# A change to a kernel

A Trainium2 kernel in raw Bass. Each change is traced through the code before it is run; then its result is given, and at the end why.

## The inputs

From the reference program:

~~~python
kernel_name = 'mk_conv_preact_d2_conv_nchw64_ce596e'
_drawn_inputs = setup_inputs
def setup_inputs(seed: int = 0):
    np.random.seed(seed)
    _w = jnp.asarray
    def _rec_inputs():
        import jax
        import jax.numpy as jnp
        _gk = jax.random.key(seed)
        x = 1.508e-05 + 1 * jax.random.normal(jax.random.fold_in(_gk, 1), (16, 64, 256, 256), jnp.float32)
        return x
    x = _rec_inputs()
    def _L0_conv_setup():
        import jax, jax.numpy as jnp
        import numpy as np
        from jax import lax
        EPS = 1e-08
        def _depthwise_sobel(x):
            c = x.shape[1]
            kx = jnp.array([[-1.0, 0.0, 1.0], [-2.0, 0.0, 2.0], [-1.0, 0.0, 1.0]], dtype=x.dtype)
            ky = jnp.array([[1.0, 2.0, 1.0], [0.0, 0.0, 0.0], [-1.0, -2.0, -1.0]], dtype=x.dtype)
            wx = jnp.tile(kx[None, None], (c, 1, 1, 1))
            wy = jnp.tile(ky[None, None], (c, 1, 1, 1))
            dn = lax.conv_dimension_numbers(x.shape, wx.shape, ('NCHW', 'OIHW', 'NCHW'))
            gx = lax.conv_general_dilated(x, wx, window_strides=(1, 1), padding='SAME', dimension_numbers=dn, feature_group_count=c)
            gy = lax.conv_general_dilated(x, wy, window_strides=(1, 1), padding='SAME', dimension_numbers=dn, feature_group_count=c)
            return jnp.sqrt(gx * gx + gy * gy + EPS)
        key = jax.random.key(seed)
        x = jax.random.normal(key, (16, 64, 256, 256), dtype=jnp.float32)
        return {'x': x}
    _L0_conv_all = _L0_conv_setup()
    _L0_conv_in = {k: v for k, v in _L0_conv_all.items() if k in ()}
    del _L0_conv_all
    def _L1_conv_setup():
        import jax, jax.numpy as jnp
        import numpy as np
        NC = 64
        B, H, W = (32, 128, 128)
        key = jax.random.key(seed)
        kx, = jax.random.split(key, 1)
        x = jax.random.normal(kx, (B, NC, H, W), dtype=jnp.float32)
        exp_param = jnp.eye(NC, dtype=jnp.float32)[:, :, None, None]
        bias = jnp.zeros((NC, 1, 1), dtype=jnp.float32)
        return {'x': x, 'exp_param': exp_param, 'bias': bias}
    _L1_conv_all = _L1_conv_setup()
    _L1_conv_in = {k: v for k, v in _L1_conv_all.items() if k in ('exp_param', 'bias', )}
    del _L1_conv_all
    return {
        "x": x,
        "L1_conv_exp_param": _L1_conv_in["exp_param"],
        "L1_conv_bias": _L1_conv_in["bias"],
    }
def setup_inputs(seed=0):
    import zlib
    import numpy as np
    out = dict(_drawn_inputs(seed))
    spreads = {'L1_conv_bias': (0.0, 0.419)}
    factors = {}
    for name, (base, spread) in spreads.items():
        noise = np.random.default_rng([zlib.crc32(name.encode()), seed]).standard_normal(out[name].shape)
        drawn = base * np.exp(spread * noise) if base else spread * noise
        out[name] = jnp.asarray(drawn.astype(out[name].dtype))
    for name, factor in factors.items():
        out[name] = (out[name] * factor).astype(out[name].dtype)
    return out
~~~

## The kernel

This version passes the check below.

~~~python
from contextlib import ExitStack
import concourse.bass as bass
from concourse import mybir
F32 = mybir.dt.float32
ALU = mybir.AluOpType
ACT = mybir.ActivationFunctionType
P = 128
ROWS = 4
BANK = 512
STAT = 6
GN_EPS = 1e-5
SOBEL_EPS = 1e-8
LOG_SHIFT = 0.1
def build(nc, x, exp_param, bias, eye, neg_eye, group_mean, out):
    IMAGES, C, H, W = x.shape
    HALF = H // 2
    N = ROWS * W
    CH = HALF // ROWS
    PAIRS = CH // 2
    GROUP = 4
    BN = N // BANK
    BROWS = BANK // W
    LATE = 12
    EARLY = CH - LATE
    BOXED = EARLY - 2
    LAG = LATE + 2
    SHARE = 192
    MINE = N - SHARE
    WARM_A, WARM_Y, WARM_B = 3, 6, 3
    assert 2 * C == P and HALF % (2 * ROWS) == 0 and BANK % W == 0 and EARLY % 4 == 0 and LATE % GROUP == 0
    x_dram = x.rearrange("b c (h r) w -> b h c (r w)", h=2)
    out_dram = out.rearrange("b c (h r) w -> b h c (r w)", h=2)
    with ExitStack() as ctx:
        def sb(name, shape):
            return ctx.enter_context(nc.sbuf_tensor(name, shape, F32))
        def ps(name):
            return [ctx.enter_context(nc.psum_tensor(f"{name}{u}", [P, N], F32)) for u in range(4)]
        def sem(name):
            return ctx.enter_context(nc.semaphore(name))
        image = sb("image", [P, (HALF + 2) * W])
        pair_sum = sb("pair_sum", [P, 2, ROWS, W + 2])
        box = sb("box", [P, 2 * ROWS, W + 1])
        work = [sb(f"work{i}", [P, N])[:] for i in range(2)]
        top_box = sb("top_box", [P, 1, W + 1])
        late = sb("late", [P, LATE * N])
        plus = sb("plus", [P, P])
        minus = sb("minus", [P, P])
        grp = sb("grp", [P, P])
        mix = sb("mix", [P, P])
        bias_sb = sb("bias_sb", [P, 1])
        eps_sobel = sb("eps_sobel", [P, 1])
        eps_gn = sb("eps_gn", [P, 1])
        shift = sb("shift", [P, 1])
        bn = sb("bn", [P, CH * BN * STAT])
        aggr = sb("aggr", [P, 2])
        gx = sb("gx", [P, 2])
        sx = sb("sx", [P, 4])
        y_sum = sb("y_sum", [P, CH])
        y_sq = sb("y_sq", [P, CH])
        ry = sb("ry", [P, 2])
        my = sb("my", [P, 2])
        gy = sb("gy", [P, 2])
        sy = sb("sy", [P, 5])
        log_var = sb("log_var", [P, 1])
        scale_y = sb("scale_y", [P, 1])
        psum = ps("psum")
        mix_psum = psum[2:]
        p_buf = logs = work
        top_pair = work[1][:, 0:W + 2].rearrange("p (r w) -> p r w", r=1)
        box_flat = box.rearrange("p r w -> p (r w)")
        pair_flat = pair_sum.rearrange("p u r w -> p u (r w)")
        exps = [pair_flat[:, u, 0:N] for u in range(2)]
        const_in = sem("const_in")
        const_set = sem("const_set")
        mix_zero = sem("mix_zero")
        halo_in = sem("halo_in")
        chunk_in = [sem("chunk_in0"), sem("chunk_in1")]
        late_loaded = sem("late_loaded")
        boxed_loaded = sem("boxed_loaded")
        boxed_in = sem("boxed_in")
        late_in = sem("late_in")
        chunk_out = [sem("chunk_out0"), sem("chunk_out1")]
        FIRST_IN = [(EARLY // GROUP + 1) // 2 * 32, EARLY // GROUP // 2 * 32]
        PAIR_IN = [EARLY // 4 * 32, (EARLY // 4 - 1) * 32]
        PAIR_OUT = CH // 4 * 32
        bn_done = sem("bn_done")
        x_stat = sem("x_stat")
        x_grouped = sem("x_grouped")
        padded = sem("padded")
        pairs_done = sem("pairs_done")
        top_done = sem("top_done")
        box_done = sem("box_done")
        carry_used = sem("carry_used")
        p_ready = sem("p_ready")
        q_ready = sem("q_ready")
        p_squared = sem("p_squared")
        q_squared = sem("q_squared")
        summed = sem("summed")
        pe_summed = sem("pe_summed")
        rooted = sem("rooted")
        y_ready = sem("y_ready")
        y_squared = sem("y_squared")
        y_stat = sem("y_stat")
        y_grouped = sem("y_grouped")
        y_scaled = sem("y_scaled")
        clamped = sem("clamped")
        logged = sem("logged")
        mixed = sem("mixed")
        exped = sem("exped")
        final = sem("final")
        dve_final = sem("dve_final")
        PADS = 5
        CONSTS = 7
        LATE_IN = LATE // 2 * 16
        LATE_LOADED = LATE // GROUP * 32
        X_STATS = 8
        Y_STATS = 7
        def rows(k, n=N, ahead=0):
            return image[:, bass.ds(k * N + (1 + ahead) * W, n)]
        def rows3(k, ahead=0):
            return rows(k, ahead=ahead).rearrange("p (r w) -> p r w", w=W)
        def first_loads():
            late = [(k, late_in, 8 * (k - EARLY)) for k in range(EARLY, CH, GROUP)]
            early = [(k, chunk_in[k // GROUP % 2], 32 * (k // GROUP // 2)) for k in range(0, EARLY, GROUP)]
            order = []
            while early or late:
                order.append(late.pop(0) if late and len(early) <= 2 * len(late) - 2 or not early else early.pop(0))
            return order
        block = ctx.enter_context(nc.Block())
        @block.sync
        def _(sp):
            def load(n, k, dst, count, signal):
                for h in range(2):
                    sp.dma_start(dst[h * C:(h + 1) * C, :],
                                 x_dram[bass.ds(n, 1), h, :, bass.ds(k * N, count * N)].rearrange("b c f -> (b c) f")
                                 ).then_inc(signal, 16)
            def place(k, count=1):
                return image[:, bass.ds(k * N + W, count * N)]
            def halos(n):
                sp.dma_start(image[C:P, 0:W],
                             x_dram[bass.ds(n, 1), 0, :, (HALF - 1) * W:HALF * W].rearrange("b c f -> (b c) f")
                             ).then_inc(halo_in, 16)
                sp.dma_start(image[0:C, (HALF + 1) * W:(HALF + 2) * W],
                             x_dram[bass.ds(n, 1), 1, :, 0:W].rearrange("b c f -> (b c) f")
                             ).then_inc(halo_in, 16)
            def store(n, pair, v):
                sp.wait_ge(final, n * CH + 2 * pair + 2)
                sp.wait_ge(dve_final, n * CH + 2 * pair + 2)
                for h in range(2):
                    sp.dma_start(out_dram[bass.ds(n, 1), h, :, bass.ds(pair * (2 * N), 2 * N)].rearrange("b c f -> (b c) f"),
                                 image[h * C:(h + 1) * C, bass.ds(pair * (2 * N) + W, 2 * N)]).then_inc(chunk_out[v], 16)
            def stored(n, quad, v):
                sp.wait_ge(chunk_out[v], n * PAIR_OUT + 32 * quad + 32)
            for k, signal, landed in first_loads():
                if landed > 0:
                    sp.wait_ge(signal, landed)
                load(0, k, place(k, GROUP), GROUP, signal)
            halos(0)
            for dst, src in ((plus[:], eye), (minus[:], neg_eye), (grp[:], group_mean)):
                sp.dma_start(dst, src).then_inc(const_in, 16)
            sp.wait_ge(mix_zero, 1)
            for h in range(2):
                sp.dma_start(mix[h * C:(h + 1) * C, h * C:(h + 1) * C],
                             exp_param.rearrange("i j a b -> i (j a b)")).then_inc(const_in, 16)
                sp.dma_start(bias_sb[h * C:(h + 1) * C, :],
                             bias.rearrange("c a b -> c (a b)")).then_inc(const_in, 16)
            with sp.Fori(0, IMAGES - 1) as n:
                sp.wait_ge(late_in, n * LATE_IN + LATE_IN)
                for g in range(LATE // GROUP):
                    load(n + 1, EARLY + g * GROUP, late[:, g * GROUP * N:(g + 1) * GROUP * N], GROUP, late_loaded)
                sp.wait_ge(pairs_done, n * CH + CH)
                halos(n + 1)
                sp.wait_ge(q_ready, n * CH + CH)
                sp.wait_ge(p_ready, n * CH + CH)
                load(n + 1, BOXED, box_flat[:, 0:2 * N], 2, boxed_loaded)
                store(n, 0, 0)
                store(n, 1, 1)
                def replace(pair, quad, v):
                    stored(n, quad, v)
                    sp.wait_ge(chunk_in[v], n * PAIR_IN[v] + (32 * quad + FIRST_IN[v]))
                    load(n + 1, 2 * pair, place(2 * pair, 2), 2, chunk_in[v])
                    store(n, pair + 2, v)
                with sp.Fori(0, EARLY // 4 - 1) as t:
                    for v in range(2):
                        replace(2 * t + v, t, v)
                replace(EARLY // 2 - 2, EARLY // 4 - 1, 0)
                stored(n, EARLY // 4 - 1, 1)
                sp.wait_ge(boxed_loaded, n * 32 + 32)
                sp.dma_start(place(BOXED, 2), box_flat[:, 0:2 * N]).then_inc(boxed_in, 16)
                store(n, EARLY // 2 + 1, 1)
                for pair in range(EARLY // 2, PAIRS):
                    stored(n, pair // 2, pair % 2)
                    sp.wait_ge(late_loaded, n * LATE_LOADED + LATE_LOADED)
                    sp.dma_start(place(2 * pair, 2), late[:, (2 * pair - EARLY) * N:(2 * pair - EARLY + 2) * N]
                                 ).then_inc(late_in, 16)
                    if pair + 2 < PAIRS:
                        store(n, pair + 2, pair % 2)
            last = IMAGES - 1
            with sp.Fori(0, PAIRS // 2) as t:
                for v in range(2):
                    store(last, 2 * t + v, v)
            for v in range(2):
                stored(last, CH // 4 - 1, v)
        @block.gpsimd
        def _(pool):
            nc.gpsimd.memset(mix[:], 0.0).then_inc(mix_zero, 1)
            for t, v in ((eps_sobel, SOBEL_EPS), (eps_gn, GN_EPS), (shift, LOG_SHIFT)):
                nc.gpsimd.memset(t[:], v).then_inc(const_set, 1)
            def pair_rows(n, k, u):
                if not (isinstance(k, int) and k < 2):
                    pool.wait_ge(box_done, n * CH + k - 1)
                nc.gpsimd.tensor_tensor(pair_sum[:, u, :, 1:W + 1], rows3(k), rows3(k, ahead=1),
                                        ALU.add).then_inc(pairs_done, 1)
            def finish(n, k, u):
                pool.wait_ge(exped, n * CH + k + 1)
                nc.gpsimd.tensor_tensor(rows(k, MINE), exps[u][:, 0:MINE], rows(k, MINE), ALU.add).then_inc(final, 1)
            def rest_of_pairs(n):
                with pool.Fori(0, EARLY // 2 - 2) as t:
                    for u in range(2):
                        pair_rows(n, 2 * t + 2 + u, u)
                pair_rows(n, EARLY - 2, 0)
                pool.wait_ge(late_in, n * LATE_IN + LATE_IN)
                pair_rows(n, EARLY - 1, 1)
                with pool.Fori(0, LATE // 2 - 1) as t:
                    for u in range(2):
                        pair_rows(n, 2 * t + EARLY + u, u)
                pair_rows(n, CH - 2, 0)
                pool.wait_ge(padded, n * PADS + PADS)
                pool.wait_ge(halo_in, n * 32 + 32)
                pair_rows(n, CH - 1, 1)
            pool.wait_ge(bn_done, CH)
            pair_rows(0, 0, 0)
            pair_rows(0, 1, 1)
            with pool.Fori(0, IMAGES - 1) as n:
                rest_of_pairs(n)
                with pool.Fori(0, PAIRS - 1) as t:
                    for u in range(2):
                        finish(n, 2 * t + u, u)
                pool.wait_ge(bn_done, n * CH + CH + LAG + 3)
                finish(n, CH - 2, 0)
                pool.wait_ge(final, n * CH + CH - 1)
                pool.wait_ge(dve_final, n * CH + CH - 1)
                pair_rows(n + 1, 0, 0)
                finish(n, CH - 1, 1)
                pool.wait_ge(final, n * CH + CH)
                pool.wait_ge(dve_final, n * CH + CH)
                pair_rows(n + 1, 1, 1)
            rest_of_pairs(IMAGES - 1)
            with pool.Fori(0, PAIRS) as t:
                for u in range(2):
                    finish(IMAGES - 1, 2 * t + u, u)
        @block.vector
        def _(dve):
            v = nc.vector
            def chunk_stats(k, tile, at):
                for b in range(BN):
                    i = v.bn_stats(bn[:, bass.ds(k * (BN * STAT) + b * STAT, STAT)], tile[:, bass.ds(at + b * BANK, BANK)])
                i.then_inc(bn_done, 1)
            def x_aggregate(n):
                s = n * X_STATS
                dve.wait_ge(bn_done, n * CH + CH)
                v.memset(sx[:, 2:3], 0.0)
                v.bn_aggr(aggr[:], bn[:]).then_inc(x_stat, 1)
                dve.wait_ge(x_stat, s + 1)
                v.scalar_tensor_tensor(out=aggr[:, 1:2], in0=aggr[:, 0:1], scalar=aggr[:, 0:1], in1=aggr[:, 1:2],
                                       op0=ALU.mult, op1=ALU.add).then_inc(x_stat, 1)
            def x_group(n):
                s = n * X_STATS
                dve.wait_ge(x_grouped, n + 1)
                v.tensor_copy(gx[:], psum[0][:, 0:2]).then_inc(x_stat, 1)
                dve.wait_ge(x_stat, s + 3)
                v.tensor_scalar(sx[:, 0:1], gx[:, 0:1], 2.0, None, ALU.mult).then_inc(x_stat, 1)
                v.tensor_scalar(sx[:, 1:2], gx[:, 0:1], bias_sb[:, 0:1], -1.0, ALU.add, ALU.mult)
                v.tensor_scalar(sx[:, 2:3], gx[:, 0:1], gx[:, 0:1], None, ALU.mult).then_inc(x_stat, 1)
                dve.wait_ge(x_stat, s + 5)
                v.tensor_tensor(sx[:, 2:3], gx[:, 1:2], sx[:, 2:3], ALU.subtract).then_inc(x_stat, 1)
                dve.wait_ge(x_stat, s + 6)
                v.tensor_scalar(sx[:, 3:4], sx[:, 2:3], GN_EPS, 0.5, ALU.add, ALU.mult).then_inc(x_stat, 1)
                dve.wait_ge(x_stat, s + 7)
                v.reciprocal(sx[:, 3:4], sx[:, 3:4]).then_inc(x_stat, 1)
            def top(n):
                dve.wait_ge(halo_in, n * 32 + 32)
                dve.wait_ge(padded, n * PADS + PADS - 1)
                v.tensor_tensor(top_pair[:, 0, 1:W + 1], image[:, 0:W], image[:, W:2 * W], ALU.add).then_inc(top_done, 1)
                dve.wait_ge(top_done, 2 * n + 1)
                v.tensor_tensor(top_box[:, 0], top_pair[:, 0, 0:W + 1], top_pair[:, 0, 1:W + 2],
                                ALU.add).then_inc(top_done, 1)
            def boxes(n, k, u):
                dve.wait_ge(pairs_done, n * CH + k + 1)
                if isinstance(k, int) and k == 1:
                    dve.wait_ge(padded, n * PADS + PADS)
                if not (isinstance(k, int) and k < 2):
                    dve.wait_ge(carry_used, n * CH + k)
                    dve.wait_ge(p_ready, n * CH + k)
                v.tensor_tensor(box[:, u * ROWS:(u + 1) * ROWS], pair_sum[:, u, :, 0:W + 1], pair_sum[:, u, :, 1:W + 2],
                                ALU.add).then_inc(box_done, 1)
            def p_difference(n, k, u):
                dve.wait_ge(box_done, n * CH + k + 1)
                if isinstance(k, int) and k == 0:
                    dve.wait_ge(top_done, 2 * n + 2)
                if not (isinstance(k, int) and k < 2):
                    dve.wait_ge(summed, n * CH + k - 1)
                    dve.wait_ge(pe_summed, n * CH + k - 1)
                dst = p_buf[u].rearrange("p (r w) -> p r w", w=W)
                if u == 0:
                    above = top_box if isinstance(k, int) and k == 0 else box[:, 2 * ROWS - 1:2 * ROWS]
                    v.tensor_tensor(dst[:, 0:1], above[:, :, 1:W + 1], box[:, 0:1, 0:W], ALU.subtract)
                    v.tensor_tensor(dst[:, 1:ROWS], box[:, 0:ROWS - 1, 1:W + 1], box[:, 1:ROWS, 0:W],
                                    ALU.subtract).then_inc(p_ready, 1)
                else:
                    v.tensor_tensor(dst, box[:, ROWS - 1:2 * ROWS - 1, 1:W + 1], box[:, ROWS:2 * ROWS, 0:W],
                                    ALU.subtract).then_inc(p_ready, 1)
            def add_squares(n, k, z):
                dve.wait_ge(q_squared, n * CH + k + 1)
                v.tensor_tensor(psum[z][:, 0:BANK], psum[z][:, 0:BANK], p_buf[z % 2][:, 0:BANK], ALU.add).then_inc(summed, 1)
            def add_root(n, k, z):
                dve.wait_ge(rooted, n * CH + k + 1)
                v.scalar_tensor_tensor(out=rows(k), in0=psum[z][:], scalar=bias_sb[:, 0:1], in1=rows(k), op0=ALU.add,
                                       op1=ALU.add, accum_out=y_sum[:, bass.ds(k, 1)]).then_inc(y_ready, 1)
            def phase_a(n):
                top(n)
                for k in range(4):
                    boxes(n, k, k % 2)
                    if k == 3:
                        add_root(n, 0, 0)
                    p_difference(n, k, k % 2)
                    if k > 0:
                        add_squares(n, k - 1, k - 1)
                with dve.Fori(0, CH // 4 - 1) as t:
                    for j in range(4):
                        k = 4 * t + 4 + j
                        boxes(n, k, j % 2)
                        add_root(n, k - 3, (j + 1) % 4)
                        p_difference(n, k, j % 2)
                        add_squares(n, k - 1, (j + 3) % 4)
                add_root(n, CH - 3, 1)
                add_squares(n, CH - 1, 3)
                add_root(n, CH - 2, 2)
                add_root(n, CH - 1, 3)
            def y_stats(n, between):
                s = n * Y_STATS
                dve.wait_ge(y_ready, n * CH + CH)
                v.reduce_sum(ry[:, 0:1], y_sum[:], mybir.AxisListType.X).then_inc(y_stat, 1)
                between(0)
                dve.wait_ge(y_squared, n * CH + CH)
                v.reduce_sum(ry[:, 1:2], y_sq[:], mybir.AxisListType.X).then_inc(y_stat, 1)
                dve.wait_ge(y_stat, s + 2)
                v.tensor_scalar(my[:, 0:1], ry[:, 0:1], 1.0 / (HALF * W), bias_sb[:, 0:1], ALU.mult, ALU.subtract)
                v.tensor_scalar(my[:, 1:2], ry[:, 1:2], 1.0 / (HALF * W), None, ALU.mult).then_inc(y_stat, 1)
                dve.wait_ge(y_grouped, n + 1)
                v.tensor_tensor(sy[:, 0:1], psum[0][:, 0:1], gx[:, 0:1], ALU.subtract).then_inc(y_stat, 1)
                v.tensor_copy(gy[:], psum[0][:, 0:2])
                v.tensor_scalar(sy[:, 4:5], psum[0][:, 0:1], bias_sb[:, 0:1], None, ALU.add).then_inc(y_stat, 1)
                dve.wait_ge(y_stat, s + 5)
                v.tensor_tensor(sy[:, 1:2], sy[:, 0:1], sy[:, 0:1], ALU.mult).then_inc(y_stat, 1)
                dve.wait_ge(y_stat, s + 6)
                v.tensor_tensor(sy[:, 2:3], gy[:, 1:2], sy[:, 1:2], ALU.subtract).then_inc(y_stat, 1)
            def clamp(n, k, u):
                if not (isinstance(k, int) and k < 2):
                    dve.wait_ge(mixed, n * CH + k - 1)
                v.tensor_scalar(logs[u], rows(k), sy[:, 4:5], sy[:, 4:5], ALU.max, ALU.subtract).then_inc(clamped, 1)
            def finish_share(n, k, u):
                dve.wait_ge(exped, n * CH + k + 1)
                v.tensor_tensor(rows(k, N)[:, MINE:N], exps[u][:, MINE:N], rows(k, N)[:, MINE:N], ALU.add).then_inc(dve_final, 1)
            def phase_b(n, more):
                def late_stats(j):
                    if more:
                        if j == 0:
                            dve.wait_ge(late_loaded, n * LATE_LOADED + LATE_LOADED)
                        if j == LATE:
                            dve.wait_ge(boxed_loaded, n * 32 + 32)
                        if j < LATE:
                            chunk_stats(EARLY + j, late, j * N)
                        else:
                            chunk_stats(BOXED + j - LATE, box_flat, (j - LATE) * N)
                y_stats(n, late_stats)
                clamp(n, 0, 0)
                clamp(n, 1, 1)
                late_stats(1)
                for k in range(2, LAG):
                    clamp(n, k, k % 2)
                    late_stats(k)
                    finish_share(n, k - 2, k % 2)
                def early_stats(k, quad, v, odd):
                    if more:
                        if not odd:
                            dve.wait_ge(chunk_in[v], n * PAIR_IN[v] + (32 * quad + FIRST_IN[v] + 32))
                        chunk_stats(k, image, k * N + W)
                with dve.Fori(0, (CH - LAG - 2) // 4) as t:
                    for j in range(4):
                        clamp(n, 4 * t + j + LAG, j % 2)
                        early_stats(4 * t + j, t, j // 2, j % 2)
                        finish_share(n, 4 * t + j + LAG - 2, j % 2)
                for k in range(CH - 2, CH):
                    clamp(n, k, k % 2)
                    finish_share(n, k - 2, k % 2)
                early_stats(CH - 2 - LAG, (CH - 2 - LAG) // 4, (CH - 2 - LAG) // 2 % 2, 0)
                finish_share(n, CH - 2, 0)
                early_stats(CH - 1 - LAG, (CH - 1 - LAG) // 4, (CH - 1 - LAG) // 2 % 2, 1)
                if more:
                    x_aggregate(n + 1)
                finish_share(n, CH - 1, 1)
                if more:
                    x_group(n + 1)
                    dve.wait_ge(boxed_in, n * 16 + 16)
            for first, signal, landed in first_loads():
                dve.wait_ge(signal, landed + 32)
                for k in range(first, first + GROUP):
                    chunk_stats(k, image, k * N + W)
            dve.wait_ge(const_in, 16 * CONSTS)
            x_aggregate(0)
            x_group(0)
            with dve.Fori(0, IMAGES - 1) as n:
                phase_a(n)
                phase_b(n, True)
            phase_a(IMAGES - 1)
            phase_b(IMAGES - 1, False)
        @block.scalar
        def _(act):
            a = nc.scalar
            def pad(n, first):
                act.wait_ge(x_stat, n * X_STATS + 4)
                a.copy(image[0:C, 0:W], gx[0:C, 0:1].broadcast_to([C, W])).then_inc(padded, 1)
                a.copy(image[C:P, (HALF + 1) * W:(HALF + 2) * W], gx[C:P, 0:1].broadcast_to([C, W])).then_inc(padded, 1)
                a.copy(top_pair[:, 0, 0:W + 2:W + 1], sx[:, 0:1].broadcast_to([P, 2])).then_inc(padded, 1)
                for u in range(2):
                    if not first:
                        act.wait_ge(final, n * CH - 1 + u)
                        act.wait_ge(dve_final, n * CH - 1 + u)
                    a.copy(pair_flat[:, u, 0:ROWS * (W + 2)].rearrange("p (r w) -> p r w", w=W + 2)[:, :, 0:W + 2:W + 1],
                           sx[:, 0:1].broadcast_to([P, 2 * ROWS]).rearrange("p (r c) -> p r c", c=2)).then_inc(padded, 1)
                    if u == 0:
                        a.preload_act_table_set("sqrt_and_others")
            def square_p(n, k, u):
                act.wait_ge(p_ready, n * CH + k + 1)
                a.activation(p_buf[u], p_buf[u], ACT.Square).then_inc(p_squared, 1)
            def square_q(n, k, z):
                act.wait_ge(q_ready, n * CH + k + 1)
                a.activation(psum[z][:], psum[z][:], ACT.Square).then_inc(q_squared, 1)
            def root(n, k, z):
                act.wait_ge(summed, n * CH + k + 1)
                act.wait_ge(pe_summed, n * CH + k + 1)
                a.activation(psum[z][:], psum[z][:], ACT.Sqrt, bias=eps_sobel[:, 0:1], scale=sx[:, 3:4]).then_inc(rooted, 1)
            def square_y(n, k, z):
                act.wait_ge(y_ready, n * CH + k + 1)
                a.activation(psum[z][:], rows(k), ACT.Square, bias=sx[:, 1:2],
                             accum_out=y_sq[:, bass.ds(k, 1)]).then_inc(y_squared, 1)
            def phase_a(n, first=False):
                pad(n, first)
                for k in range(4):
                    square_p(n, k, k % 2)
                    square_q(n, k, k)
                    if k == 1:
                        act.wait_ge(x_stat, n * X_STATS + X_STATS)
                    if k > 0:
                        root(n, k - 1, k - 1)
                square_y(n, 0, 0)
                with act.Fori(0, CH // 4 - 1) as t:
                    for j in range(4):
                        k = 4 * t + 4 + j
                        square_p(n, k, j % 2)
                        square_y(n, k - 3, (j + 1) % 4)
                        square_q(n, k, j)
                        root(n, k - 1, (j + 3) % 4)
                root(n, CH - 1, 3)
                for k in range(CH - 3, CH):
                    square_y(n, k, k % 4)
            def log(n, k, u):
                act.wait_ge(clamped, n * CH + k + 1)
                a.activation(logs[u], logs[u], ACT.Ln, bias=shift[:, 0:1], scale=scale_y[:, 0:1]).then_inc(logged, 1)
            def exp(n, k, u):
                act.wait_ge(mixed, n * CH + k + 1)
                if not (isinstance(k, int) and k < 2):
                    act.wait_ge(final, n * CH + k - 1)
                    act.wait_ge(dve_final, n * CH + k - 1)
                a.activation(exps[u], mix_psum[u][:], ACT.Exp).then_inc(exped, 1)
            def phase_b(n):
                a.preload_act_table_set("natural_log_exp_and_others")
                act.wait_ge(y_stat, n * Y_STATS + Y_STATS)
                a.activation(log_var[:], sy[:, 2:3], ACT.Ln, bias=eps_gn[:, 0:1]).then_inc(y_scaled, 1)
                act.wait_ge(y_scaled, 2 * n + 1)
                a.activation(scale_y[:], log_var[:], ACT.Exp, scale=-0.5).then_inc(y_scaled, 1)
                act.wait_ge(y_scaled, 2 * n + 2)
                log(n, 0, 0)
                log(n, 1, 1)
                exp(n, 0, 0)
                log(n, 2, 0)
                exp(n, 1, 1)
                log(n, 3, 1)
                exp(n, 2, 0)
                with act.Fori(0, PAIRS - 2) as t:
                    for u in range(2):
                        k = 2 * t + 4 + u
                        log(n, k, u)
                        exp(n, k - 1, 1 - u)
                exp(n, CH - 1, 1)
            act.wait_ge(const_set, 3)
            phase_a(0, True)
            phase_b(0)
            with act.Fori(1, IMAGES) as n:
                phase_a(n)
                phase_b(n)
        @block.tensor
        def _(pe):
            def q_difference(n, k, z):
                pe.wait_ge(box_done, n * CH + k + 1)
                if isinstance(k, int) and k == 0:
                    pe.wait_ge(top_done, 2 * n + 2)
                if not (isinstance(k, int) and k < 4):
                    pe.wait_ge(y_squared, n * CH + k - 3)
                for bank in range(BN):
                    dst = psum[z][:, bank * BANK:(bank + 1) * BANK]
                    r = z % 2 * ROWS + bank * BROWS
                    nc.tensor.matmul(dst, plus[:], box[:, r:r + BROWS, 1:W + 1], start=True, stop=False)
                    if r == 0:
                        above = top_box[:, 0] if isinstance(k, int) and k == 0 else box[:, 2 * ROWS - 1]
                        nc.tensor.matmul(dst[:, 0:W], minus[:], above[:, 0:W], start=False, stop=False)
                        i = nc.tensor.matmul(dst[:, W:BANK], minus[:], box[:, 0:BROWS - 1, 0:W], start=False, stop=True)
                    else:
                        i = nc.tensor.matmul(dst, minus[:], box[:, r - 1:r - 1 + BROWS, 0:W], start=False, stop=True)
                    if bank == 0:
                        i.then_inc(carry_used, 1)
                i.then_inc(q_ready, 1)
            def sum_squares(n, k, z):
                pe.wait_ge(q_squared, n * CH + k + 1)
                for bank in range(1, BN):
                    columns = slice(bank * BANK, (bank + 1) * BANK)
                    i = nc.tensor.matmul(psum[z][:, columns], plus[:], p_buf[z % 2][:, columns], start=False, stop=True,
                                         skip_group_check=True)
                i.then_inc(pe_summed, 1)
            def warm(count, z):
                for _ in range(count):
                    nc.tensor.matmul(psum[z][:, 0:BANK], plus[:], image[:, W:W + BANK], start=True, stop=True)
            def group(src, signal):
                nc.tensor.matmul(psum[0][:, 0:2], grp[:], src[:], start=True, stop=True).then_inc(signal, 1)
            def mix_channels(n, k, u):
                pe.wait_ge(logged, n * CH + k + 1)
                if not (isinstance(k, int) and k < 2):
                    pe.wait_ge(exped, n * CH + k - 1)
                for b in range(BN):
                    i = nc.tensor.matmul(mix_psum[u][:, b * BANK:(b + 1) * BANK], mix[:], logs[u][:, b * BANK:(b + 1) * BANK],
                                         start=True, stop=True)
                i.then_inc(mixed, 1)
            pe.wait_ge(const_in, 16 * CONSTS)
            with pe.Fori(0, IMAGES) as n:
                pe.wait_ge(x_stat, n * X_STATS + 2)
                group(aggr, x_grouped)
                warm(WARM_A, 1)
                q_difference(n, 0, 0)
                for k in range(1, 4):
                    q_difference(n, k, k)
                    sum_squares(n, k - 1, k - 1)
                with pe.Fori(0, CH // 4 - 1) as t:
                    for j in range(4):
                        k = 4 * t + 4 + j
                        q_difference(n, k, j)
                        sum_squares(n, k - 1, (j + 3) % 4)
                sum_squares(n, CH - 1, 3)
                pe.wait_ge(y_squared, n * CH + CH - 3)
                warm(WARM_Y, 0)
                pe.wait_ge(y_stat, n * Y_STATS + 3)
                group(my, y_grouped)
                warm(WARM_B, 1)
                mix_channels(n, 0, 0)
                mix_channels(n, 1, 1)
                with pe.Fori(0, PAIRS - 1) as t:
                    for u in range(2):
                        mix_channels(n, 2 * t + 2 + u, u)
def kernel(x, L1_conv_exp_param, L1_conv_bias):
    import numpy as np
    import concourse.bacc as bacc
    from concourse.bass_utils import run_bass_kernel_spmd
    nc = bacc.Bacc("TRN2", target_bir_lowering=False, num_devices=1)
    part = np.arange(P)
    channel = part % (P // 2)
    eye = np.eye(P, dtype=np.float32)
    same_group = (channel[:, None] // 2 == channel[None, :] // 2).astype(np.float32) / 4
    arrays = {
        "x": np.ascontiguousarray(x),
        "exp_param": np.ascontiguousarray(L1_conv_exp_param),
        "bias": np.ascontiguousarray(L1_conv_bias),
        "eye": eye,
        "neg_eye": -eye,
        "group_mean": same_group,
    }
    aps = [nc.dram_tensor(k, a.shape, mybir.dt.from_np(a.dtype), kind="ExternalInput").ap() for k, a in arrays.items()]
    out = nc.dram_tensor("out", x.shape, F32, kind="ExternalOutput").ap()
    build(nc, *aps, out)
    r = run_bass_kernel_spmd(nc, [arrays], core_ids=[0])
    return r.results[0]["out"]
~~~

## The check

Each version is built for the chip and then run in the instruction-level simulator with its race detector on. The run must end, and the outputs must be finite and agree with the reference within bounds. A version can fail by a data race, a semaphore race, a deadlock, NaN or inf, wrong values, a read of memory that it has not written, or a refusal by the build. The simulator fills memory that was never written with NaN and refuses most reads of bytes that still belong to an earlier tile.

## Change 1, to the kernel above

~~~diff
--- before.py
+++ after.py
@@ -113,6 +113,7 @@
         CONSTS = 7
         LATE_IN = LATE // 2 * 16
         LATE_LOADED = LATE // GROUP * 32
+        PE_SUMS = CH - 1
         X_STATS = 8
         Y_STATS = 7
         def rows(k, n=N, ahead=0):
@@ -300,7 +301,7 @@
                     dve.wait_ge(top_done, 2 * n + 2)
                 if not (isinstance(k, int) and k < 2):
                     dve.wait_ge(summed, n * CH + k - 1)
-                    dve.wait_ge(pe_summed, n * CH + k - 1)
+                    dve.wait_ge(pe_summed, n * PE_SUMS + k - 1)
                 dst = p_buf[u].rearrange("p (r w) -> p r w", w=W)
                 if u == 0:
                     above = top_box if isinstance(k, int) and k == 0 else box[:, 2 * ROWS - 1:2 * ROWS]
@@ -310,29 +311,34 @@
                 else:
                     v.tensor_tensor(dst, box[:, ROWS - 1:2 * ROWS - 1, 1:W + 1], box[:, ROWS:2 * ROWS, 0:W],
                                     ALU.subtract).then_inc(p_ready, 1)
-            def add_squares(n, k, z):
+            def add_squares(n, k, z, columns=BANK):
                 dve.wait_ge(q_squared, n * CH + k + 1)
-                v.tensor_tensor(psum[z][:, 0:BANK], psum[z][:, 0:BANK], p_buf[z % 2][:, 0:BANK], ALU.add).then_inc(summed, 1)
+                v.tensor_tensor(psum[z][:, 0:columns], psum[z][:, 0:columns], p_buf[z % 2][:, 0:columns],
+                                ALU.add).then_inc(summed, 1)
             def add_root(n, k, z):
                 dve.wait_ge(rooted, n * CH + k + 1)
                 v.scalar_tensor_tensor(out=rows(k), in0=psum[z][:], scalar=bias_sb[:, 0:1], in1=rows(k), op0=ALU.add,
                                        op1=ALU.add, accum_out=y_sum[:, bass.ds(k, 1)]).then_inc(y_ready, 1)
             def phase_a(n):
-                top(n)
                 for k in range(4):
                     boxes(n, k, k % 2)
+                    if k == 0:
+                        top(n)
                     if k == 3:
                         add_root(n, 0, 0)
                     p_difference(n, k, k % 2)
                     if k > 0:
                         add_squares(n, k - 1, k - 1)
-                with dve.Fori(0, CH // 4 - 1) as t:
+                def step(k, j, columns=BANK):
+                    boxes(n, k, j % 2)
+                    add_root(n, k - 3, (j + 1) % 4)
+                    p_difference(n, k, j % 2)
+                    add_squares(n, k - 1, (j + 3) % 4, columns)
+                with dve.Fori(0, CH // 4 - 2) as t:
                     for j in range(4):
-                        k = 4 * t + 4 + j
-                        boxes(n, k, j % 2)
-                        add_root(n, k - 3, (j + 1) % 4)
-                        p_difference(n, k, j % 2)
-                        add_squares(n, k - 1, (j + 3) % 4)
+                        step(4 * t + 4 + j, j)
+                for j in range(4):
+                    step(CH - 4 + j, j, N if j == 3 else BANK)
                 add_root(n, CH - 3, 1)
                 add_squares(n, CH - 1, 3)
                 add_root(n, CH - 2, 2)
@@ -439,7 +445,8 @@
                 a.activation(psum[z][:], psum[z][:], ACT.Square).then_inc(q_squared, 1)
             def root(n, k, z):
                 act.wait_ge(summed, n * CH + k + 1)
-                act.wait_ge(pe_summed, n * CH + k + 1)
+                if not (isinstance(k, int) and k == CH - 2):
+                    act.wait_ge(pe_summed, n * PE_SUMS + (PE_SUMS if isinstance(k, int) and k == CH - 1 else k + 1))
                 a.activation(psum[z][:], psum[z][:], ACT.Sqrt, bias=eps_sobel[:, 0:1], scale=sx[:, 3:4]).then_inc(rooted, 1)
             def square_y(n, k, z):
                 act.wait_ge(y_ready, n * CH + k + 1)
@@ -455,16 +462,24 @@
                     if k > 0:
                         root(n, k - 1, k - 1)
                 square_y(n, 0, 0)
-                with act.Fori(0, CH // 4 - 1) as t:
-                    for j in range(4):
-                        k = 4 * t + 4 + j
-                        square_p(n, k, j % 2)
-                        square_y(n, k - 3, (j + 1) % 4)
+                def step(k, j):
+                    square_p(n, k, j % 2)
+                    square_y(n, k - 3, (j + 1) % 4)
+                    if isinstance(k, int) and k == CH - 1:
+                        root(n, k - 1, (j + 3) % 4)
+                        square_q(n, k, j)
+                    else:
                         square_q(n, k, j)
                         root(n, k - 1, (j + 3) % 4)
+                with act.Fori(0, CH // 4 - 2) as t:
+                    for j in range(4):
+                        step(4 * t + 4 + j, j)
+                for j in range(4):
+                    step(CH - 4 + j, j)
+                square_y(n, CH - 3, 1)
                 root(n, CH - 1, 3)
-                for k in range(CH - 3, CH):
-                    square_y(n, k, k % 4)
+                square_y(n, CH - 2, 2)
+                square_y(n, CH - 1, 3)
             def log(n, k, u):
                 act.wait_ge(clamped, n * CH + k + 1)
                 a.activation(logs[u], logs[u], ACT.Ln, bias=shift[:, 0:1], scale=scale_y[:, 0:1]).then_inc(logged, 1)
@@ -504,8 +519,6 @@
         def _(pe):
             def q_difference(n, k, z):
                 pe.wait_ge(box_done, n * CH + k + 1)
-                if isinstance(k, int) and k == 0:
-                    pe.wait_ge(top_done, 2 * n + 2)
                 if not (isinstance(k, int) and k < 4):
                     pe.wait_ge(y_squared, n * CH + k - 3)
                 for bank in range(BN):
@@ -513,9 +526,12 @@
                     r = z % 2 * ROWS + bank * BROWS
                     nc.tensor.matmul(dst, plus[:], box[:, r:r + BROWS, 1:W + 1], start=True, stop=False)
                     if r == 0:
-                        above = top_box[:, 0] if isinstance(k, int) and k == 0 else box[:, 2 * ROWS - 1]
-                        nc.tensor.matmul(dst[:, 0:W], minus[:], above[:, 0:W], start=False, stop=False)
-                        i = nc.tensor.matmul(dst[:, W:BANK], minus[:], box[:, 0:BROWS - 1, 0:W], start=False, stop=True)
+                        nc.tensor.matmul(dst[:, W:BANK], minus[:], box[:, 0:BROWS - 1, 0:W], start=False, stop=False)
+                        above = box[:, 2 * ROWS - 1]
+                        if isinstance(k, int) and k == 0:
+                            pe.wait_ge(top_done, 2 * n + 2)
+                            above = top_box[:, 0]
+                        i = nc.tensor.matmul(dst[:, 0:W], minus[:], above[:, 0:W], start=False, stop=True)
                     else:
                         i = nc.tensor.matmul(dst, minus[:], box[:, r - 1:r - 1 + BROWS, 0:W], start=False, stop=True)
                     if bank == 0:
@@ -550,11 +566,15 @@
                 for k in range(1, 4):
                     q_difference(n, k, k)
                     sum_squares(n, k - 1, k - 1)
-                with pe.Fori(0, CH // 4 - 1) as t:
+                with pe.Fori(0, CH // 4 - 2) as t:
                     for j in range(4):
                         k = 4 * t + 4 + j
                         q_difference(n, k, j)
                         sum_squares(n, k - 1, (j + 3) % 4)
+                for k in range(CH - 4, CH):
+                    q_difference(n, k, k % 4)
+                    if k < CH - 1:
+                        sum_squares(n, k - 1, (k - 1) % 4)
                 sum_squares(n, CH - 1, 3)
                 pe.wait_ge(y_squared, n * CH + CH - 3)
                 warm(WARM_Y, 0)
~~~

### Trace

1. The diff in order, with CH=32, W=256, N=1024, BN=2, BROWS=2. Each `psum[z]` spans two 2 KiB banks.
   - `PE_SUMS = 31` is a new count for `pe_summed`.
   - DVE `p_difference` changes its `pe_summed` threshold.
   - `add_squares` gains a width.
   - DVE `phase_a` moves `top(n)` after `boxes(n, 0, 0)`. Its loop is cut by one trip and the last four chunks are unrolled. Chunk 30 is summed over all N columns.
   - ACT `root` drops or changes its `pe_summed` wait. The ACT tail is reordered.
   - PE `q_difference` waits on `top_done` later and swaps two matmuls.
   - PE's loop is cut by one trip, and `sum_squares` of chunk 30 is dropped.

2. Count of `pe_summed`. The prelude sums chunks 0..2 (3 increments). The loop runs 6 trips of 4, k=4..27, and sums 3..26 (24). The unrolled part, k=28..30, sums 27..29 (3). Then chunk 31 gives 1. The total is 31 per image, equal to PE_SUMS.
   - `p_difference` at k=2 needs n*31+1, which is chunk 0. At k=16 it needs n*31+15, which is chunk 14. At k=31 it needs n*31+30, which is chunk 29. Each is chunk k-2, the previous user of `p_buf[u]`.
   - `root(31)` waits n*31+31, which is chunk 31. `root(29)` waits n*31+30. The numbers agree.

3. Chunk 30. Does anything still add its columns 512..1023? DVE step(31, 3, N) calls `add_squares(n, 30, 2, N)`, which covers both banks of `psum[2]` with `p_buf[0]`. It waits `q_squared >= n*32+31`. ACT issued `square_p(30)` before `square_q(30)`, and the ScalarE queue is strict FIFO. `root(30)` waits `summed >= n*32+31`, the increment of that full-width add. PE is meanwhile in `psum[3]`, so no bank is shared. The operation has one PSUM tensor input and one SBUF input, within the one-PSUM-input limit for VectorE in the Trainium skill's PSUM page.

4. Can the new ACT order lock up? At step 31 ACT runs square_p(31), square_y(28), root(30), square_q(31), then square_y(29), root(31), square_y(30), square_y(31).
   - root(30) needs DVE add_squares(30), which needs only q_squared for chunk 30, from step 30.
   - DVE reaches it after add_root(28) (root(28) ran in step 29) and p_difference(31) (summed and pe_summed for chunk 29).
   - PE q_difference(31) needs `y_squared >= n*32+28`, from square_y(27) in step 30.
   - DVE then does add_root(29), which waits for root(29) from step 30. add_squares(31) waits for square_q(31), which follows root(30) and closes without a cycle.
   - square_y(29) needs add_root(29), which comes before add_squares(31) on DVE. root(31) needs the add on bank 0 of `psum[3]` and the PE sum on bank 1. Both have their inputs.

5. PE accumulation. The first matmul covers the whole bank with start=True. The two following ones cover columns 256..511 and then 0..255, each with start=False, so each adds where bits are set. Swapping disjoint column ranges changes no sum. `carry_used` is still attached to the last matmul of bank 0, which now reads row 7 of `box`. For k=0 the wait `top_done >= 2n+2` stands before the read of `top_box`.

6. Moved `top(n)`. Which waits did it place before `boxes(n, 0, 0)`? It holds `dve.wait_ge(halo_in, n * 32 + 32)` and `dve.wait_ge(padded, n * PADS + PADS - 1)`. The halo wait is not needed by `boxes(0)`, which reads only `pair_sum`.
   The padded wait has value n*5+4. ACT's `pad` increments it after: the upper image pad (1), the lower image pad (2), `top_pair` edges (3), `pair_flat` u=0 edges (4), u=1 edges (5). So 4 is exactly the write of columns 0 and W+1 of `pair_sum[:, 0]`.

7. Does `boxes(n, 0, 0)` still have an ordering with that write? It reads `pair_sum[:, u, :, 0:W + 1]` (column 0) and `pair_sum[:, u, :, 1:W + 2]` (column 257). Its waits at k=0 are `pairs_done >= n*32+1` only. The wait `padded >= n*PADS+PADS` is under `k == 1`, and carry_used and p_ready are skipped for k < 2.

8. Could `pairs_done` imply the pad? For image 0, Pool runs `pair_rows(0, 0, 0)` after `bn_done >= 32` and waits for nothing from ACT's pad. It writes columns 1..256 only. For n>=1, Pool waits on `final`, `dve_final` and `bn_done`. None of these comes after image n's pad.
   Could DVE's own stream imply it? Before `phase_a(0)` comes `x_group(0)`, whose waits are x_grouped and x_stat, raised by PE and DVE. ACT starts the pad at x_stat 4. DVE continues through x_stat 8 with small operations and waits for nothing from ACT. In later images the last waits are x_group and `boxed_in`, again not the pad. The ACT copy and the DVE read are unordered.

9. What the early read sees. In image 0 nothing else writes columns 0 and 257 of `pair_sum[:, 0]`: the `exps` use of `pair_flat` begins in phase_b. ACT has three copies and a fourth to run after x_stat 4, against a few [P,1] operations on DVE, so the read may well come first and meet bytes that nothing has written. In later images the edges hold leftovers of exps or old pads. The missing order exists on every schedule, whereas a read of unwritten bytes depends on timing.

10. Remaining places. `top` reads image columns 0..511 before `add_root(n, 0, 0)` rewrites them, on the same engine, and DVE's wait `top_done >= 2n+1` inside `top` covers that read. Chunk 2's `pair_rows` waits `box_done >= n*32+1` and rewrites `pair_sum[:, 0]` at columns 1..256 only, after the box read. `top_pair` lies in `work[1]`, first overwritten by p_difference(1), later than `top`; `top` keeps its own padded wait. `box` is free because phase_b waits `boxed_in`. These hold.

11. The count change, the full-width add and the reordering trace clean. The moved `top(n)` takes away the only order between ACT's fourth pad copy and `boxes(n, 0, 0)`. A data race on `pair_sum[:, 0]` edge columns is expected at image 0. A read of the unwritten edges is the second possibility if timing exposes it before the detector reports.

Verdict before the run: it fails with a data race (chance of passing: 4 in 100).

### Result

The version failed with a data race.

~~~text
RaceCondition: Single-core race (core 0)
READ(pair_sum) without proper synchronization with prior op WRITE(pair_sum) which is Activation instruction #4, but this READ is only synchronized with Activation instructions through #0.
Prior Instruction I-2185 : ACT TensorCopy out=[dt.float32@pair_sum_set:[[2064, 128], [258, 4], [257, 2]]] in=[dt.float32@sx_set:[[4, 128], [0, 4], [0, 2]]]  update:S[padded]++1
Current Instruction I-996 : DVE TensorTensor wait:S[pairs_done]>=R[DVE_tmp_993] out=[dt.float32@box_set:[[2056, 128], [1, 1028]]] in=[dt.float32@pair_sum_set:[[2064, 128], [258, 4], [1, 257]], dt.float32@pair_sum_set+1:[[2064, 128], [258, 4], [1, 257]]] op=AluOpType.add  update:S[box_done]++1
~~~

## Trying a fix

Steps 7 and 8 found this fault. Instruction I-996 is `boxes(n, 0, 0)`, waiting only on `pairs_done`; I-2185 is ACT's fourth pad copy, writing two edge columns of four rows. Chunk 0 needs `padded` at n*5+4 before that read.

~~~diff
--- before.py
+++ after.py
@@ -289,6 +289,6 @@
             def boxes(n, k, u):
                 dve.wait_ge(pairs_done, n * CH + k + 1)
-                if isinstance(k, int) and k == 1:
-                    dve.wait_ge(padded, n * PADS + PADS)
+                if isinstance(k, int) and k < 2:
+                    dve.wait_ge(padded, n * PADS + PADS - 1 + k)
                 if not (isinstance(k, int) and k < 2):
                     dve.wait_ge(carry_used, n * CH + k)
~~~

Chunk 0 now waits for n*5+4, which includes the copy into `pair_sum[:, 0]`; chunk 1 still waits for n*5+5. ACT raises `padded` in order and needs nothing from these boxes for its pads, so no cycle arises. The halo wait stays in the moved `top`. A fault hidden behind this early one remains possible in the swapped matmuls or the unrolled tail, but their counts of 31 and 32 agree. Chance of passing: 91 in 100.

The patched version passed the check.

The run confirms that the race is gone and that no second fault lay behind it in the simulator; the patched version was not run on a chip. The patch cures the fault. It gives up the overlap of the chunk 0 box sum with the first four pad copies, and keeps that sum ahead of the halo wait. The `padded` wait inside `top(n)` is now redundant but harmless. The swapped matmuls and the unrolled tail passed only together with the rest.

## Why change 1 failed

The deciding rule is in the Trainium skill's architecture overview: engines run in parallel and only semaphores order them. Before the change, `top(n)` stood ahead of every box, so its `padded` wait covered chunk 0 as well, by DVE's program order. A chip would be exposed too, reading unwritten or stale edges whenever DVE gets ahead. That outcome is not run.

The trace in hindsight. The forecast of the trace was right, and steps 6 to 8 decided it.

Step 5 is too broad in "the last matmul of bank 0, which now reads row 7 of `box`". That holds for even chunks after chunk 0. Chunk 0 reads `top_box`, and odd chunks, with r = 4, read rows 3 and 4. The conclusion about `carry_used` is unaffected. Step 10 is also too broad: `add_root(n, 0, 0)` writes `rows(0)`, image columns 256..1279, so of the columns that `top` reads it rewrites only 256..511. The order it claims still holds.

The patched version's pass supports steps 2 to 4 on the 31 sums per image, the full-width add and the ACT reordering, as far as the simulator goes. Step 9's early read of unwritten edges was never reached.

To carry over. When a call that contains semaphore waits is moved later on an engine's queue, list those waits and check which instructions it now follows relied on them. Here a box sum relied on a `padded` wait inside `top(n)`.
